# A change to a kernel

A Trainium2 kernel in raw Bass. Each change is traced through the code before it is run; then its result is given, and at the end why.

## The inputs

The reference program's inputs, by name, type and shape:

~~~text
x: float32 [4, 256, 128]
ctx_1024: float32 [4, 1601, 128]
L0_xattn_Wq: float32 [128, 128]
L0_xattn_bq: float32 [128]
L0_xattn_Wk: float32 [128, 128]
L0_xattn_bk: float32 [128]
L0_xattn_Wv: float32 [128, 128]
L0_xattn_bv: float32 [128]
L0_xattn_Wo: float32 [128, 128]
L0_xattn_bo: float32 [128]
L0_ffn_Wr: float32 [8, 128]
L0_ffn_W1: float32 [8, 128, 512]
L0_ffn_b1: float32 [8, 512]
L0_ffn_Wo: float32 [512, 128]
L0_ffn_bo: float32 [128]
L0_ffn_gamma: float32 [128]
L0_ffn_beta: float32 [128]
~~~

## The kernel

This version passes the check below. Parts that the changes do not touch are left out, as marked.

~~~python
from contextlib import ExitStack
import numpy as np
import concourse.bass as bass
from concourse import mybir
F32 = mybir.dt.float32
BF16 = mybir.dt.bfloat16
I32 = mybir.dt.int32
ALU = mybir.AluOpType
ACT = mybir.ActivationFunctionType
AX = mybir.AxisListType
P = 128
B, L, D = 4, 256, 128
NK = 1601
H, DH = 16, 8
TOPK = NK // 2
NI, NE = 512, 8
KC = 13
KR = NK - (KC - 1) * P
QT = L // P
G = 2 * QT
NG = B * H * QT // G
NT = B * H * QT
RING = 3
HR = 8
VD = DH + 1
PART = DH * 3
NSEG = 8
SEG = NK // NSEG
NV = 24
AIM = 8
LEAN = 0.2
SHIFT = 1.0
SLOPE = 1.0 / (2 * NK * 0.4)
STIFF0, STIFF1 = 400.0, 600.0
AIMED = float(NK - 2 * (TOPK - AIM))
XC = 2
XN = 7
XB = 3
BISECT = 48
BIG = 1e30
LOST = 1024.0
MOST = P * (int(LOST) + 1)
QSCALE = float(1.0 / np.sqrt(DH))
def build(nc, x, ctx, ctxT, WqT, bq, WkT, bk, WvT, bv, WoT, bo, WrT, W1, b1, Wf, bf, gamma, beta,
          ident_in, blocks_in, heads_in, ranks_in, firsts_in, adds_in, picks_in, out):
    with ExitStack() as es:
        def sb(name, shape, dt=F32):
            return es.enter_context(nc.sbuf_tensor(name, shape, dt))
        def sem(name):
            return es.enter_context(nc.semaphore(name))
        k_parts = nc.dram_tensor("k_parts", [B * H * PART, NK], BF16).ap()
        q_parts = [nc.dram_tensor(f"q_parts{g}", [B * H * PART, L], BF16).ap() for g in range(3)]
        tops = nc.dram_tensor("tops", [NG, P, G * 2], BF16).ap()
        SN, PN = RING * G * NK, KC * L
        arena = sb("arena", [P, SN + 2 * PN])
        S = arena[:, 0:SN]
        PT = [arena[:, SN + i * PN:SN + (i + 1) * PN].rearrange("p (c q) -> p c q", c=KC) for i in range(2)]
# ... lines 58 to 61 left out
        kst = kst_flat[:].rearrange("p (a k) -> p a k", a=HR)
        qst = sb("qst", [P, HR, L], BF16)
        V_all = sb("V_all", [P, KC, B * H * VD])
        parts = [sb(f"parts{i}", [P, L]) for i in range(2)]
        adds = sb("adds", [P, VD])
        heads_q = sb("heads_q", [P, NG * G * VD])
        cand = sb("cand", [P, G, NSEG * 8])
        top = sb("top", [P, G, NV])
        hit = sb("hit", [P, G, NV - 1])
        pick = sb("pick", [P, 2 * G, NV - 1])
        sums = sb("sums", [P, 2 * G])
        thr4, nxt = sums[:, 0:G], sums[:, G:2 * G]
        found = sb("found", [P, G])
        c_one4 = sb("c_one4", [P, G])
        rank = sb("rank", [P, G])
        seg8 = sb("seg8", [P, G])
        bad = sb("bad", [P, G])
        bad2 = sb("bad2", [P, G])
        badf = sb("badf", [1, 1])
        badi = sb("badi", [1, G + 1], I32)
        mx = sb("mx", [P, 2, G])
        shift = sb("shift", [P, NT])
        unit = sb("unit", [P, NT])
        nunit = sb("nunit", [P, NT])
        base = sb("base", [P, NT])
        trial = sb("trial", [P, NT])
        thr = sb("thr", [P, NT])
        nmax = sb("nmax", [P, NT])
        sgn = [sb(f"sgn{i}", [P, NT]) for i in range(2)]
        c_neg = sb("c_neg", [P, G])
        f_off, w_off, i_off = (sb(n, [P, G]) for n in ("f_off", "w_off", "i_off"))
        slope, goal = sb("slope", [P, G]), sb("goal", [P, G])
        f_at = sb("f_at", [P, G])
        f_lo, f_hi, f_u, gain = (sb(n, [P, QT]) for n in ("f_lo", "f_hi", "f_u", "gain"))
        top_w = sb("top_w", [P, G])
        top_hl = sb("top_hl", [P, G, 2], BF16)
        lo, hi, mid, cnt, keep, w0, w1, w2 = (sb(n, [P, 1]) for n in ("lo", "hi", "mid", "cnt", "keep", "w0", "w1", "w2"))
# ... lines 99 to 102 left out
        firsts = sb("firsts", [P, NE])
        ones = sb("ones", [P, 1])
        wo = sb("wo", [P, D])
        wr = sb("wr", [P, NE])
# ... lines 107 to 109 left out
        ps = es.enter_context(nc.psum_tensor("ps", [P, 8, 512], F32))
        psf = ps[:].rearrange("p a b -> p (a b)")
        used = [0]
        def carve(n, dt=F32):
            a = arena[:, used[0]:used[0] + n]
            used[0] += n
            if dt == BF16:
                a = a.bitcast(BF16)
            return a
        wq, wk, wv, bvb, blocks = (carve(D) for _ in range(5))
        cT = [carve(NK) for _ in range(2)]
# ... lines 121 to 145 left out
        T = QT * P
        def carve_from(slot):
            used[0] = slot * G * NK
        def each(n, m=B):
            return [carve(n) for _ in range(m)]
        def tiles(arr):
            return [a.rearrange("p (t d) -> p t d", t=QT) for a in arr]
        carve_from(2)
        xb = each(T)
# ... lines 155 to 172 left out
        def w1_at(e, c):
            return (V_all[:, e, c * P:c * P + P] if c < 3 else
                    V_all[:, NE + e // 3, e % 3 * P:e % 3 * P + P])
        kfree = kst_flat[:].bitcast(F32)
# ... lines 177 to 224 left out
        s_badr = sem("s_badr")
        s_badc = sem("s_badc")
        s_bad = sem("s_bad")
        s_sel = sem("s_sel")
# ... lines 229 to 258 left out
        s_oc = sem("s_oc")
        s_mk = sem("s_mk")
        s_xm = sem("s_xm")
        s_xu = sem("s_xu")
        s_gl = sem("s_gl")
        s_dn = sem("s_dn")
        s_ads = sem("s_ads")
        s_st2 = sem("s_st2")
        s_sd2 = sem("s_sd2")
        s_fin = sem("s_fin")
        s_out = sem("s_out")
        NW = 6
        NCONST = 9
        ps_parts = ps[:, 7, 0:L]
        ps_heads = ps[:, 7, L:L + QT * VD]
        def ps_x(x):
            return ps[:, 4 + x % XB, :]
        def ps_bad(g):
            return ps_x(g * 2 * XN)[0:1, 0:G]
        CHAIN = [0, 1, 2, 6]
        UP = [0, 0, 4, 0]
        def ps_chain(b):
            return ps[:, CHAIN[b], 0:T]
        def ps_up(b, c):
            return ps[:, UP[b] + c // 2, c % 2 * T:c % 2 * T + T]
        ps_down = ps[:, 7, 0:T]
        ps_mask = ps[:, 2, 0:T]
        def S_at(g, k, a=0, n=NK):
            at = (g % RING * G + k) * NK + a
            return S[:, at:at + n]
        def S_dyn(g, k):
            return S[:, bass.ds(k * NK + g % RING * G * NK, NK)]
        def col(t, n=1):
            return slice(t, t + n)
        def col_dyn(g, k):
            return bass.ds(k + g * G, 1)
        def stages(s):
            return [0 <= s - i < NG for i in range(5)] + [s + 1 < NG]
        block = es.enter_context(nc.Block())
        @block.sync
        def _(sp):
            def column(vec):
                return vec.rearrange("(p a) -> p a", a=1)
            full = (KC - 1) * P
            def stacked(n):
                if n >= HR:
                    sp.wait_ge(s_x, XN * (n - HR + 1))
                if n >= 1:
                    sp.wait_ge(s_stk, 96 * n)
                rows = slice(n * PART, (n + 1) * PART)
                for g in range(3):
                    at = slice(PART * g, PART * (g + 1))
                    sp.dma_start(kst[at, n % HR, :], k_parts[rows, :]).then_inc(s_stk, 16)
                    sp.dma_start(qst[at, n % HR, :], q_parts[g][rows, :]).then_inc(s_stk, 16)
            def highest(g):
                sp.wait_ge(s_tw, g + 1)
                sp.dma_start(tops[g], top_hl[:].rearrange("p k c -> p (k c)")).then_inc(s_tst, 16)
                sp.wait_ge(s_tst, 16 * (g + 1))
                if g >= 1:
                    sp.wait_ge(s_tld, 64 * g)
                for a in range(2):
                    for c in range(2):
                        sp.dma_start(qst[3 * PART + c:3 * PART + c + 1, (g * 2 + a) % HR, :].rearrange("o (t p) -> o t p", p=P),
                                     tops[g].rearrange("p (o k c) -> c o k p", o=1, c=2)[c, :, a * QT:(a + 1) * QT, :],
                                     allow_slow_non_contiguous=True).then_inc(s_tld, 16)
            def inputs(b):
                if b >= 2:
                    sp.wait_ge(s_m, b - 1)
                    sp.wait_ge(s_pxn, b - 1)
                i = b % 2
                sp.dma_start(cT[i], ctxT[b * D:b * D + D, :]).then_inc(s_pin[i], 16)
                sp.dma_start(xin[i], x[b * L:b * L + L, :].rearrange("(t p) d -> p t d", p=P)).then_inc(s_pin[i], 16)
                sp.dma_start(cx[i][:, 0:KC - 1, 0:D],
                             ctx[b * NK:b * NK + full, :].rearrange("(c p) d -> p c d", p=P)).then_inc(s_pin[i], 16)
                sp.dma_start(cx[i][0:KR, KC - 1, 0:D], ctx[b * NK + full:(b + 1) * NK, :]).then_inc(s_pin[i], 16)
# ... lines 334 to 366 left out
            def epilogue_loads(s):
                if s == NG - 1:
                    sp.wait_ge(s_av, NT // QT // B * (B - 1))
                    sp.dma_start(V_all[:, 0:NE, 0:3 * P], W1[:, :, 0:3 * P].rearrange("e d n -> d e n")).then_inc(s_ew, 16)
                    for e in range(0, NE, 3):
                        n = min(3, NE - e)
                        sp.dma_start(V_all[:, NE + e // 3, 0:n * P].rearrange("p (e n) -> p e n", e=n),
                                     W1[e:e + n, :, 3 * P:].rearrange("e d n -> d e n")).then_inc(s_ew, 16)
                if s == NG:
                    sp.wait_ge(s_msk, G * (NG - RING + 1))
                    for b in range(B):
                        sp.dma_start(xb[b].rearrange("p (n d) -> p n d", n=QT),
                                     x[b * T:b * T + T, :].rearrange("(n p) d -> p n d", p=P)).then_inc(s_ex, 16)
                    sp.dma_start(b1s[0:NE, :], b1).then_inc(s_ew, 16)
                    sp.wait_ge(s_x, 2 * XN * (NG - 2))
                    sp.dma_start(picks, picks_in).then_inc(s_epk, 16)
                if s == NG + 2:
                    sp.wait_ge(s_msk, NT)
                    for dst, src in ((bfb, bf), (gab, gamma), (beb, beta)):
                        sp.dma_start(dst, src.rearrange("(a d) -> a d", a=1).broadcast_to([P, D])).then_inc(s_late, 16)
                if s == NG + 1:
                    sp.wait_ge(s_msk, G * (NG - RING + 2))
                    sp.dma_start(wfs, Wf.rearrange("(c p) d -> p c d", p=P)).then_inc(s_ew, 16)
            for s in range(NG + 4):
                on = stages(s)
                if on[1]:
                    highest(s - 1)
                if on[5]:
                    stacked(2 * s + 2)
                    stacked(2 * s + 3)
                else:
                    epilogue_loads(s)
            for b in range(B):
                sp.wait_ge(s_fin, b + 1)
                sp.dma_start(out[b * T:b * T + T, :].rearrange("(n p) d -> p n d", p=P),
                             ey[b].rearrange("p (n d) -> p n d", n=QT)).then_inc(s_out, 16)
            sp.wait_ge(s_out, 16 * B)
        @block.gpsimd
        def _(pool):
            for i in range(2):
                pool.memset(cx[i][:, :, D:D + 1], 1.0)
            pool.memset(ones[:], 1.0)
            pool.memset(eps5[:], 1e-5)
            pool.memset(eps12[:], 1e-12)
            pool.memset(c_one4[:], 1.0)
            pool.memset(c_neg[:], -1.0)
            pool.memset(V_all[:].rearrange("p c (a d) -> p (c a) d", d=VD)[:, :, DH:VD], 1.0)
            pool.drain().then_inc(s_cset1, 1)
            pool.memset(kst_flat[64:P, :], 1.0)
            pool.drain().then_inc(s_cset, 1)
            def highest(g):
                c = col(g * G, G)
                pool.wait_ge(s_nm, g + 1)
                if g >= 1:
                    pool.wait_ge(s_tst, 16 * g)
                pool.tensor_tensor(top_w[:], nmax[:, c], shift[:, c], ALU.add)
                pool.drain()
                pool.tensor_copy(top_hl[:, :, 0], top_w[:])
                pool.drain()
                pool.tensor_tensor(top_hl[:, :, 1], top_w[:], top_hl[:, :, 0], ALU.subtract).then_inc(s_tw, 1)
            def weigh(f, stiff):
                pool.tensor_tensor(i_off[:], f, f, ALU.mult)
                pool.drain()
                pool.tensor_scalar(i_off[:], i_off[:], stiff, None, ALU.add)
                pool.drain()
                pool.tensor_tensor(i_off[:], i_off[:], c_neg[:], ALU.pow)
                pool.drain()
                pool.tensor_tensor(w_off[:], f, i_off[:], ALU.mult)
                pool.drain()
            def first_step(g, h):
                pool.wait_ge(s_cnt[0], G * g + (h + 1) * QT)
                for j in range(QT):
                    t = g * G + h * QT + j
                    pool.tensor_scalar(trial[:, col(t)], sgn[0][:, col(t)], nunit[:, col(t)], base[:, col(t)],
                                       ALU.mult, ALU.add).then_inc(s_thr[1], 1)
            def after_first(g):
                pool.tensor_scalar(f_off[:], sgn[0][:, col(g * G, G)], -1.0, AIMED, ALU.mult, ALU.add)
                pool.drain()
                weigh(f_off[:], STIFF0)
            def gains(f, h):
                for j in range(QT):
                    k = h * QT + j
                    pool.tensor_scalar(gain[:, col(j)], f[:, col(k)], w_off[:, col(k)], 1.0, ALU.mult, ALU.add)
            def second_step(g, h):
                pool.wait_ge(s_cnt[1], G * g + (h + 1) * QT)
                c, k = col(g * G + h * QT, QT), col(h * QT, QT)
                pool.tensor_scalar(f_at[:, k], sgn[1][:, c], -1.0, AIMED, ALU.mult, ALU.add)
                pool.drain()
                gains(f_at, h)
                pool.tensor_tensor(f_u[:], f_at[:, k], unit[:, c], ALU.mult)
                pool.drain()
                pool.tensor_scalar(gain[:], gain[:], 0.4, 2.2, ALU.max, ALU.min)
                pool.drain()
                for j in range(QT):
                    t = g * G + h * QT + j
                    pool.tensor_scalar(trial[:, col(t)], f_u[:, col(j)], gain[:, col(j)], trial[:, col(t)],
                                       ALU.mult, ALU.add).then_inc(s_thr[2], 1)
                pool.tensor_tensor(slope[:, k], gain[:], unit[:, c], ALU.mult)
                pool.drain()
            def after_second(g):
                pool.tensor_tensor(goal[:], trial[:, col(g * G, G)], unit[:, col(g * G, G)], ALU.add)
                weigh(f_at[:], STIFF1)
            def third_step(g, h):
                pool.wait_ge(s_cnt[2], G * g + (h + 1) * QT)
                c, k = col(g * G + h * QT, QT), col(h * QT, QT)
                pool.tensor_scalar(f_off[:, k], sgn[0][:, c], -1.0, AIMED, ALU.mult, ALU.add)
                pool.tensor_scalar(f_lo[:], sgn[0][:, c], LEAN - 1, AIMED * (1 - LEAN), ALU.mult, ALU.add)
                pool.tensor_scalar(f_hi[:], sgn[0][:, c], -1 - LEAN, AIMED * (1 + LEAN), ALU.mult, ALU.add)
                pool.drain()
                gains(f_off, h)
                for j in range(QT):
                    pool.tensor_scalar(f_u[:, col(j)], f_lo[:, col(j)], f_hi[:, col(j)], slope[:, col(h * QT + j)],
                                       ALU.max, ALU.mult)
                pool.drain()
                pool.tensor_scalar(gain[:], gain[:], 0.4, 2.2, ALU.max, ALU.min)
                pool.drain()
                for j in range(QT):
                    t = g * G + h * QT + j
                    pool.tensor_scalar(trial[:, col(t)], f_u[:, col(j)], gain[:, col(j)], goal[:, col(h * QT + j)],
                                       ALU.mult, ALU.add).then_inc(s_thr[3], 1)
            def settle(g):
                n = NV - 1
                pool.wait_ge(s_top, g + 1)
                pool.tensor_tensor(hit[:], ranks[:].unsqueeze(1).broadcast_to([P, G, n]),
                                   rank[:].unsqueeze(2).broadcast_to([P, G, n]), ALU.subtract)
                pool.tensor_tensor(bad2[:], top[:, :, 1], trial[:, col(g * G, G)], ALU.subtract)
                pool.drain()
                pool.tensor_scalar(hit[:], hit[:], 0.0, None, ALU.is_equal)
                pool.tensor_scalar(bad2[:], bad2[:], 0.0, None, ALU.is_lt)
                pool.drain()
                pool.tensor_tensor(pick[:, 0:G, :], hit[:], top[:, :, 0:n], ALU.mult)
                pool.tensor_tensor(pick[:, G:2 * G, :], hit[:], top[:, :, 1:n + 1], ALU.mult)
                pool.drain()
                while n > 3:
                    m = (n + 1) // 2
                    pool.tensor_tensor(pick[:, :, 0:n - m], pick[:, :, 0:n - m], pick[:, :, m:n], ALU.add)
                    pool.drain()
                    n = m
                pool.tensor_tensor(pick[:, :, 0], pick[:, :, 0], pick[:, :, 1], ALU.add)
                pool.drain()
                pool.tensor_tensor(sums[:], pick[:, :, 0], pick[:, :, 2], ALU.add)
                pool.drain()
                pool.tensor_tensor(bad[:], seg8[:], thr4, ALU.subtract)
                pool.tensor_scalar(found[:], thr4, 0.0, None, ALU.is_gt)
                pool.tensor_tensor(thr[:, col(g * G, G)], thr4, c_one4[:], ALU.mult)
                pool.tensor_tensor(nxt, nxt, thr4, ALU.subtract)
                pool.drain()
                pool.tensor_scalar(bad[:], bad[:], 0.0, None, ALU.is_lt)
                pool.tensor_scalar(nxt, nxt, 0.0, None, ALU.is_equal)
                pool.drain()
                pool.tensor_tensor(bad[:], bad[:], bad2[:], ALU.mult)
                pool.drain()
                pool.tensor_tensor(bad[:], bad[:], found[:], ALU.mult)
                pool.drain()
                pool.tensor_scalar(bad[:], bad[:], -LOST, LOST, ALU.mult, ALU.add)
                pool.drain()
                pool.tensor_tensor(bad[:], bad[:], nxt, ALU.add).then_inc(s_badr, 1)
            pool.wait_ge(s_st0, B)
            for s in range(NG + 4):
                on = stages(s)
                if on[1]:
                    first_step(s - 1, 0)
                    first_step(s - 1, 1)
                    after_first(s - 1)
                    highest(s - 1)
                if s == NG:
                    pool.wait_ge(s_ex, 16 * B)
                    for h in range(B):
                        pool.tensor_tensor(xb[h].rearrange("p (n d) -> p n d", n=QT),
                                           xb[h].rearrange("p (n d) -> p n d", n=QT),
                                           bob[:].unsqueeze(1).broadcast_to([P, QT, D]), ALU.add).then_inc(s_exb, 1)
                if on[1]:
                    second_step(s - 1, 0)
                    second_step(s - 1, 1)
                    after_second(s - 1)
                    third_step(s - 1, 0)
                    third_step(s - 1, 1)
                if on[2]:
                    settle(s - 2)
                if s == NG:
                    pool.wait_ge(s_epk, 16)
                    pool.tensor_copy(picks_b, picks).then_inc(s_epb, 1)
            pool.wait_ge(s_late, 48)
            for h in range(B):
                pool.wait_ge(s_xn, h + 1)
                for dst, src, vec in ((xnb, xn2, bfb), (x1b, x1, beb)):
                    pool.tensor_tensor(dst[h].rearrange("p (n d) -> p n d", n=QT),
                                       src[h].rearrange("p (n d) -> p n d", n=QT),
                                       vec.unsqueeze(1).broadcast_to([P, QT, D]), ALU.add).then_inc(s_ads, 1)
        @block.scalar
        def _(act):
            act.wait_ge(s_cset1, 1)
            act.wait_ge(s_w, 16 * NW)
            for b in range(B + 1):
                if b < B:
# ... lines 562 to 580 left out
            def count(g, r, k):
                t = g * G + k
                if r == 0:
                    if k == 0 and g >= 1:
                        act.wait_ge(s_cnt[3], G * g)
                    act.wait_ge(s_ev, t + 1)
                else:
                    act.wait_ge(s_thr[r], t + 1)
                act.activation(signs[:, k, :], S_at(g, k), ACT.Sign, bias=trial[:, col(t)], scale=-1.0,
                               accum_out=sgn[r % 2][:, col(t)]).then_inc(s_cnt[r], 1)
            def weights(g, i):
                x = g * 2 * XN + i
                h, j = i // XN, i % XN
                if j == 0 and g >= 1:
                    act.wait_ge(s_av, (g - 1) * 2 + h + 1)
                act.wait_ge(s_x, x + 1)
                n, m = (XC, P) if j < XN - 1 else (KC - XC * j, KR)
                act.activation(PT[h][0:m, XC * j:XC * j + n, :],
                               ps_x(x)[0:m, 0:n * L].rearrange("p (c q) -> p c q", c=n), ACT.Exp).then_inc(s_exp, 1)
            def copy_parts(g, h):
                n = g * 2 + h
                act.wait_ge(s_av, n + 1)
                if n >= 2:
                    act.wait_ge(s_cb, n - 1)
                act.activation(parts[h][:], ps_parts, ACT.Copy).then_inc(s_pt, 1)
            def heads_out(g, h):
                n = g * 2 + h
                act.wait_ge(s_cb, n + 1)
                act.activation(heads_q[:, n * QT * VD:(n + 1) * QT * VD], ps_heads, ACT.Copy).then_inc(s_ao, 1)
            def heads_back(h):
                act.wait_ge(s_hb, h + 1)
                act.activation(ecnT[h], ps_chain(h), ACT.Copy).then_inc(s_hc, 1)
            def deviation(h):
                act.wait_ge(s_st1, h + 1)
                act.activation(estd[h], eag[h][:, :, 1], ACT.Sqrt, bias=eps5[:]).then_inc(s_sd1, 1)
            def normed_T(h):
                act.wait_ge(s_xt, h + 1)
                act.activation(xnT2[h], ps_chain(h), ACT.Copy).then_inc(s_xc, 1)
            def choice_T(h):
                act.wait_ge(s_ot, h + 1)
                act.activation(oneT_b[h], ps_chain(h)[0:NE, :], ACT.Copy)
                act.activation(oneT[h], ps_chain(h)[0:NE, :], ACT.Copy).then_inc(s_oc, 1)
            def gelu(h):
                act.wait_ge(s_xu, NE * (h + 1))
                for c in range(NI // P):
                    act.activation(hT[h][:, c, :], ps_up(h, c), ACT.Gelu).then_inc(s_gl, 1)
            def last_deviation(h):
                act.wait_ge(s_st2, h + 1)
                act.activation(estd[h], eag[h][:, :, 1], ACT.Sqrt, bias=eps12[:]).then_inc(s_sd2, 1)
            def early_parts(s, k):
                for b in range(B - 1):
                    if (s, k) == (NG, 1):
                        heads_back(b)
                    if (s, k) == (NG, 2):
                        deviation(b)
                    if (s, k) == (NG, 3):
                        normed_T(b)
                    if (s, k) == (NG + 1, 0):
                        choice_T(b)
                if (s, k) == (NG + 3, 0):
                    gelu(0)
            for s in range(NG + 4):
                on = stages(s)
                def counts(r, h):
                    if on[1]:
                        for k in range(h * QT, h * QT + QT):
                            count(s - 1, r, k)
                def exps(first, last):
                    if on[3]:
                        for i in range(first, last):
                            weights(s - 3, i)
# ... lines 652 to 689 left out
        def _(pe):
            pe.wait_ge(s_w, 16 * NW)
            def values(b, first, last, done):
                if first == 0:
                    pe.wait_ge(s_pin[b % 2], 64 * (b // 2 + 1))
                    if b > 0:
                        pe.wait_ge(s_vbc, b)
                else:
                    pe.wait_ge(s_vac, b + 1)
                for c in range(first, last):
                    m = P if c < KC - 1 else KR
                    mm = pe.matmul(ps[0:m, 4 + (c - first) // 4, (c - first) % 4 * D:(c - first) % 4 * D + D],
                                   cT[b % 2][:, c * P:c * P + m], wv, start=True, stop=True)
                mm.then_inc(done, 1)
            def keys(b, first):
                if b > 0:
                    pe.wait_ge(s_kc, b)
                for c in range(first, first + 2):
                    n = min(512, NK - 512 * c)
                    mm = pe.matmul(ps[:, c, 0:n], wk, cT[b % 2][:, 512 * c:512 * c + n], start=True, stop=True)
                if first == 2:
                    mm.then_inc(s_k, 1)
            def moments_by_k(b):
                pe.wait_ge(s_mc, b + 1)
                pe.matmul(ps[:, 7, 0:D], gram[:, 0:D], wk, start=True, stop=True)
                pe.matmul(ps[0:1, 7, D:2 * D], gram[:, D:D + 1], wk, start=True, stop=True)
                pe.matmul(ps[:, 7, 2 * D:2 * D + 1], wk, gram[:, D:D + 1], start=True, stop=True).then_inc(s_mk2, 1)
            def covariance(b):
                pe.wait_ge(s_mk2c, b + 1)
                pe.matmul(ps[:, 7, 0:D], wk, t1, start=True, stop=False)
                pe.matmul(ps[:, 7, 0:D], krow[0:1, :], nkrow[0:1, :], start=False, stop=True).then_inc(s_cv, 1)
            def spread(b):
                pe.wait_ge(s_cvc, b + 1)
                pe.wait_ge(s_qp, b + 1)
                pe.matmul(ps[:, 6, 0:L], cov, qf[b % 2], start=True, stop=True).then_inc(s_z, 1)
            def variance(b):
                pe.wait_ge(s_zc, b + 1)
                for t in range(QT):
                    q = slice(t * P, t * P + P)
                    pe.matmul(ps[:, 7, t * 32:t * 32 + H], zq[:, q], heads1[:], start=True, stop=True)
                    mm = pe.matmul(ps[:, 7, t * 32 + H:t * 32 + 2 * H], qf[b % 2][:, q], mb, start=True, stop=True)
                mm.then_inc(s_vm, 1)
            def queries(b):
# ... lines 733 to 736 left out
                if b == 0:
                    pe.wait_ge(s_cset1, 1)
                else:
                    pe.wait_ge(s_vmc, b)
                for c in range(KC):
                    m = P if c < KC - 1 else KR
                    mm = pe.matmul(ps[:, 7, 0:D + 1], cx[b % 2][0:m, c, 0:D], cx[b % 2][0:m, c, :],
                                   start=(c == 0), stop=(c == KC - 1))
                mm.then_inc(s_m, 1)
                pe.wait_ge(s_pxc, b + 1)
                pe.matmul(ps[:, 6, 0:L], wq, xnT, start=True, stop=True).then_inc(s_q, 1)
            for b in range(B + 1):
                if b < B:
# ... lines 750 to 767 left out
            def weights(g, i):
                x = g * 2 * XN + i
                h, j = i // XN, i % XN
                n = g * 2 + h
                if i == 0:
# ... lines 773 to 777 left out
                for c in range(XC * j, min(XC * j + XC, KC)):
                    m = P if c < KC - 1 else KR
                    q = (c - XC * j) * L
                    pe.matmul(ps_x(x)[0:m, q:q + L], kst[0:3 * PART + 2, n % HR, c * P:c * P + m],
                              qst[0:3 * PART + 2, n % HR, :], start=True, stop=False)
                    for t in range(QT):
                        mm = pe.matmul(ps_x(x)[0:m, q + t * P:q + t * P + P], drop[h * QT + t][:, c * P:c * P + m],
                                       ident_b[:], start=False, stop=(t == QT - 1))
                mm.then_inc(s_x, 1)
            def values_of(g, h):
                n = g * 2 + h
                pe.wait_ge(s_exp, (n + 1) * XN)
                if n >= 1:
                    pe.wait_ge(s_ao, n)
                else:
                    pe.wait_ge(s_pz, 1)
                for c in range(KC):
                    m = P if c < KC - 1 else KR
                    at = c % 4 * 32
                    mm = pe.matmul(ps_parts[at:at + VD, :], V_all[0:m, c, n * VD:n * VD + VD], PT[h][0:m, c, :],
                                   start=(c < 4), stop=(c >= KC - 4))
                mm.then_inc(s_av, 1)
            def add_parts(g, h):
                n = g * 2 + h
                pe.wait_ge(s_pt, n + 1)
                for t in range(QT):
                    mm = pe.matmul(ps_heads[:, t * VD:t * VD + VD], parts[h][:, t * P:t * P + P], adds[:],
                                   start=True, stop=True)
                mm.then_inc(s_cb, 1)
            def marks(g):
                pe.wait_ge(s_badr, g + 1)
                if g >= 1:
                    pe.wait_ge(s_exp, g * 2 * XN - XB + 1)
                pe.matmul(ps_bad(g), ones[:], bad[:], start=True, stop=True).then_inc(s_badc, 1)
            def scores(s, k):
                t = s * G + k
                n = s * 2 + k // QT
                if k % QT == 0:
                    pe.wait_ge(s_stk, 96 * (n + 1))
                if t >= 1:
                    pe.wait_ge(s_ev, t)
                for a in range(0, NK, 512):
                    m = min(512, NK - a)
                    mm = pe.matmul(psf[:, a:a + m], qst[0:3 * PART, n % HR, k % QT * P:k % QT * P + P],
                                   kst[0:3 * PART, n % HR, a:a + m], start=True, stop=True)
                mm.then_inc(s_sc, 1)
            def heads_back(h):
                pe.wait_ge(s_hn, h + 1)
                if h == 3:
                    pe.wait_ge(s_exp, 2 * XN * NG)
                for t in range(QT):
                    mm = pe.transpose(ps_chain(h)[:, t * P:t * P + P], ecn[h][:, t * P:t * P + P], ident[:])
                mm.then_inc(s_hb, 1)
            def project(h):
                pe.wait_ge(s_hc, h + 1)
                for t in range(QT):
                    mm = pe.matmul(ps_chain(h)[:, t * P:t * P + P], ecnT[h][:, t * P:t * P + P], wo[:],
                                   start=True, stop=True)
                mm.then_inc(s_wo, 1)
            def normed_T(h):
                pe.wait_ge(s_xn, h + 1)
                for t in range(QT):
                    mm = pe.transpose(ps_chain(h)[:, t * P:t * P + P], xn2[h][:, t * P:t * P + P], ident[:])
                mm.then_inc(s_xt, 1)
            def route(h):
                pe.wait_ge(s_xc, h + 1)
                for t in range(QT):
                    mm = pe.matmul(ps_chain(h)[:, t * NE:t * NE + NE], xnT2[h][:, t * P:t * P + P], wr[:],
                                   start=True, stop=True)
                mm.then_inc(s_rt, 1)
            def choice_T(h):
                pe.wait_ge(s_one, h + 1)
                for t in range(QT):
                    mm = pe.transpose(ps_chain(h)[0:NE, t * P:t * P + P], eone[h][:, t, :], ident[:])
                mm.then_inc(s_ot, 1)
            def mask(h, e):
                if h + e == 0:
                    pe.wait_ge(s_epb, 1)
                if e == 0:
                    pe.wait_ge(s_oc, max(h + 1, 3))
                if h + e > 0:
                    pe.wait_ge(s_xm, h * NE + e)
                pe.matmul(ps_mask, picks_b[:, e * P:e * P + P], oneT_b[h], start=True, stop=True).then_inc(s_mk, 1)
            def up(h, e):
                if e == 0:
# ... lines 863 to 866 left out
                    if h == 2:
                        pe.wait_ge(s_exp, 2 * XN * NG)
                    if h == 3:
                        pe.wait_ge(s_gl, 2 * NI // P)
# ... lines 871 to 880 left out
            def down(h):
                pe.wait_ge(s_gl, NI // P * (h + 1))
                if h == 0:
                    pe.wait_ge(s_ao, 2 * NG)
                else:
                    pe.wait_ge(s_st2, h)
                for t in range(QT):
                    for c in range(NI // P):
                        mm = pe.matmul(ps_down[:, t * P:t * P + P], hT[h][:, c, t * P:t * P + P], wfs[:, c, :],
                                       start=(c == 0), stop=(c == NI // P - 1))
                mm.then_inc(s_dn, 1)
            def early_parts(s, k):
                for b in range(B - 1):
                    if (s, k) == (NG, 0):
                        heads_back(b)
                    if (s, k) == (NG, 1):
                        project(b)
                    if (s, k) == (NG, 2):
                        normed_T(b)
                    if (s, k) == (NG, 3):
                        route(b)
                if (s, k) == (NG + 1, 0):
                    for b in range(B - 1):
                        choice_T(b)
                if s == NG + 1 and k > 0:
                    up(0, k - 1)
                if s == NG + 2:
                    up(0, 3 + k)
                if (s, k) == (NG + 3, 0):
                    up(0, 7)
            scores(0, 0)
            for s in range(NG + 4):
                on = stages(s)
                def exps(first, last):
                    if on[3]:
                        for i in range(first, last):
                            weights(s - 3, i)
                if on[4]:
                    values_of(s - 4, 1)
                if on[4]:
                    add_parts(s - 4, 1)
                if on[3]:
                    marks(s - 3)
                exps(0, 3)
                if on[0]:
                    scores(s, 1)
                exps(3, 6)
                if s >= NG:
                    early_parts(s, 0)
                if on[0]:
                    scores(s, 2)
                exps(6, 9)
                if s >= NG:
                    early_parts(s, 1)
                if on[3]:
                    values_of(s - 3, 0)
                if on[0]:
                    scores(s, 3)
                exps(9, 12)
                if on[3]:
                    add_parts(s - 3, 0)
                if s >= NG:
                    early_parts(s, 2)
                exps(12, 14)
                if on[5]:
                    scores(s + 1, 0)
                if s >= NG:
                    early_parts(s, 3)
            down(0)
            up(1, 0)
            heads_back(3)
            up(1, 1)
            project(3)
            up(1, 2)
            up(1, 3)
            normed_T(3)
# ... lines 957 to 969 left out
        def _(dve):
            dve.wait_ge(s_cset1, 1)
            def x_statistics(b):
                dve.wait_ge(s_pin[b % 2], 64 * (b // 2 + 1))
                for t in range(QT):
                    dve.bn_stats(stats[:, t, :], xin[b % 2][:, t, :])
                dve.drain()
                for t in range(QT):
                    ins = dve.bn_aggr(agg[:, t, :], stats[:, t, :])
                ins.then_inc(s_pst, 1)
            def norm_x(b):
                dve.wait_ge(s_psd, b + 1)
                dve.reciprocal(rstd, rstd)
                dve.drain()
                for t in range(QT):
                    ins = dve.tensor_scalar(xn[:, t, :], xin[b % 2][:, t, :], agg[:, t, 0:1], rstd[:, t:t + 1],
                                            ALU.subtract, ALU.mult)
                ins.then_inc(s_pxn, 1)
# ... lines 988 to 1000 left out
            def copy_moments_by_k(b):
                dve.wait_ge(s_mk2, b + 1)
                dve.tensor_copy(t1, ps[:, 7, 0:D])
                dve.tensor_copy(krow[0:1, :], ps[0:1, 7, D:2 * D])
                dve.tensor_scalar(nkrow[0:1, :], ps[0:1, 7, D:2 * D], -1.0, None, ALU.mult)
                dve.tensor_tensor(kb, ps[:, 7, 2 * D:2 * D + 1], bkc[:], ALU.add)
                dve.drain()
                dve.tensor_scalar(mb, heads1[:], kb, None, ALU.mult).then_inc(s_mk2c, 1)
            def mask_covariance(b):
                dve.wait_ge(s_cv, b + 1)
                dve.tensor_tensor(cov, ps[:, 7, 0:D], blocks, ALU.mult).then_inc(s_cvc, 1)
            def copy_spread(b):
                dve.wait_ge(s_z, b + 1)
                dve.tensor_tensor(zq, ps[:, 6, 0:L], qf[b % 2], ALU.mult).then_inc(s_zc, 1)
            def copy_variance(b):
                dve.wait_ge(s_vm, b + 1)
                st = ps[:, 7, 0:QT * 32].rearrange("p (t s) -> p t s", t=QT)
                dve.tensor_copy(mean, st[:, :, H:2 * H])
                dve.tensor_scalar(var, st[:, :, 0:H], 0.0, None, ALU.max).then_inc(s_vmc, 1)
            def search_starts(b):
                dve.wait_ge(s_sg, b + 1)
                c = bass.ds(b * H * QT, H * QT)
                by_t = lambda arr: arr[:, c].rearrange("p (h t) -> p t h", t=QT)
                dve.tensor_scalar(by_t(unit), sig, SLOPE, None, ALU.mult)
                dve.tensor_scalar(by_t(nunit), sig, -SLOPE, None, ALU.mult)
                dve.tensor_scalar(by_t(base), sig, SHIFT + SLOPE * AIMED, None, ALU.mult)
                dve.tensor_scalar(by_t(trial), sig, SHIFT, None, ALU.mult)
                dve.scalar_tensor_tensor(by_t(shift), sig, SHIFT, mean, ALU.mult, ALU.subtract).then_inc(s_st0, 1)
            def key_residual(b, i):
                if i == 0:
                    dve.wait_ge(s_kc, b + 1)
                    dve.tensor_tensor(kres, kf[b % 2], kp[b % 2][0], ALU.subtract).then_inc(s_kr, 1)
                else:
                    dve.wait_ge(s_k1, b + 1)
                    dve.tensor_tensor(kp[b % 2][2], kres, kp[b % 2][1], ALU.subtract).then_inc(s_kp, 1)
            def query_parts(b):
                dve.wait_ge(s_m, b + 1)
                dve.tensor_scalar(gram, ps[:, 7, 0:D + 1], 1.0 / NK, None, ALU.mult).then_inc(s_mc, 1)
                dve.wait_ge(s_q, b + 1)
                if b >= 2:
# ... lines 1041 to 1081 left out
            def select(g, k):
                t = g * G + k
                dve.wait_ge(s_cnt[3], t + 1)
                sc = S_at(g, k)
                dve.scalar_tensor_tensor(y[k % 2][:], sc, trial[:, col(t)], sc, ALU.is_le, ALU.mult)
            def candidates(k):
                dve.drain()
                for i in range(NSEG):
                    e = (i + 1) * SEG if i < NSEG - 1 else NK
                    dve.max(cand[:, k, 8 * i:8 * i + 8], y[k % 2][:, i * SEG:e])
# ... lines 1092 to 1107 left out
            def bisect(g, k):
# ... lines 1109 to 1120 left out
                with dve.Fori(0, BISECT):
                    dve.tensor_tensor(mid[:], lo[:], hi[:], ALU.add)
                    dve.drain()
                    dve.tensor_scalar(mid[:], mid[:], 0.5, None, ALU.mult)
                    dve.drain()
                    dve.tensor_scalar(y[0][:], sc, mid[:], None, ALU.is_ge, ALU.add, accum_out=cnt[:])
                    dve.drain()
                    dve.tensor_scalar(keep[:], cnt[:], TOPK - 0.5, None, ALU.is_ge)
                    dve.drain()
                    dve.tensor_scalar(w0[:], keep[:], 1.0, BIG, ALU.subtract, ALU.mult)
# ... lines 1131 to 1140 left out
            def break_tie(g, k, above, under):
                sc = S_dyn(g, k)
                dve.tensor_scalar(y[0][:], sc, hi[:], None, above, ALU.add, accum_out=cnt[:])
                dve.drain()
                dve.tensor_scalar(keep[:], cnt[:], -1.0, float(TOPK), ALU.mult, ALU.add)
# ... lines 1146 to 1158 left out
            def by_tile(a):
                return a.rearrange("p (n d) -> p n d", d=D)
            def divide(h):
                a = h * H * QT
                dve.drain()
                dve.wait_ge(s_ao, 2 * NG // B * (h + 1))
                hq = heads_q[:, a * VD:(a + H * QT) * VD].rearrange("p (a t d) -> p t a d", t=QT, d=VD)
                dve.reciprocal(rz[h].rearrange("p (t a) -> p t a", t=QT), hq[:, :, :, DH])
                dve.drain()
                for t in range(QT):
                    ins = dve.tensor_tensor(ecn[h][:, t * P:t * P + P].rearrange("p (a d) -> p a d", d=DH),
                                            hq[:, t, :, 0:DH],
                                            rz[h][:, t * H:t * H + H].unsqueeze(2).broadcast_to([P, H, DH]), ALU.mult)
                ins.then_inc(s_hn, 1)
            def statistics(src, h):
                for t in range(QT):
                    dve.bn_stats(est[h][:, t, :], src[h][:, t * P:t * P + P])
                dve.drain()
                for t in range(QT):
                    ins = dve.bn_aggr(eag[h][:, t, :], est[h][:, t, :])
                return ins
            def residual(h):
                dve.wait_ge(s_exb, h + 1)
                dve.wait_ge(s_wo, h + 1)
                dve.tensor_tensor(x1[h], ps_chain(h), xb[h], ALU.add)
                dve.drain()
                statistics(x1, h).then_inc(s_st1, 1)
            def norm(h):
                dve.wait_ge(s_sd1, h + 1)
                dve.reciprocal(estd[h], estd[h])
                dve.drain()
                for t in range(QT):
                    q = slice(t * P, t * P + P)
                    ins = dve.tensor_scalar(xn2[h][:, q], x1[h][:, q], eag[h][:, t, 0:1], estd[h][:, t:t + 1],
                                            ALU.subtract, ALU.mult)
                ins.then_inc(s_xn, 1)
            def choose(h):
                logits = ps_chain(h)[:, 0:QT * NE].rearrange("p (t e) -> p t e", e=NE)
                top1 = emx[h].unsqueeze(2).broadcast_to([P, QT, NE])
                dve.wait_ge(s_rt, h + 1)
                dve.tensor_reduce(emx[h], logits, AX.X, ALU.max)
                dve.drain()
                dve.tensor_tensor(elog[h], logits, top1, ALU.is_equal)
                dve.drain()
                dve.tensor_tensor(elog[h], elog[h], firsts[:].unsqueeze(1).broadcast_to([P, QT, NE]), ALU.mult)
                dve.drain()
                dve.tensor_reduce(emx[h], elog[h], AX.X, ALU.max)
                dve.drain()
                dve.tensor_tensor(eone[h], elog[h], top1, ALU.is_equal).then_inc(s_one, 1)
            def tokens(h, e):
                if h * NE + e >= 2:
                    dve.wait_ge(s_xu, h * NE + e - 1)
                dve.wait_ge(s_mk, h * NE + e + 1)
                dve.wait_ge(s_xc, h + 1)
                dve.tensor_tensor(xm[e % 2][:, 0:T], ps_mask, xnT2[h], ALU.mult).then_inc(s_xm, 1)
            def add_up(h):
                dve.wait_ge(s_ads, 2 * h + 2)
                dve.wait_ge(s_dn, h + 1)
                dve.tensor_tensor(ey[h], ps_down, xnb[h], ALU.add)
                dve.drain()
                statistics(ey, h).then_inc(s_st2, 1)
# ... lines 1220 to 1233 left out
            def early_parts(s, k):
                for b in range(B - 1):
                    if (s, k) == (NG, 0):
                        divide(b)
                    if (s, k) == (NG, 1):
                        residual(b)
                    if (s, k) == (NG, 2):
                        norm(b)
                    if (s, k) == (NG + 1, 0):
                        choose(b)
                if s == NG + 1 and k > 0:
                    tokens(0, k - 1)
                if s == NG + 2:
                    tokens(0, 3 + k)
                if (s, k) == (NG + 3, 0):
                    tokens(0, 7)
            def evict(s, k):
                t = s * G + k
                if s >= RING:
                    dve.wait_ge(s_msk, t - RING * G + 1)
                dve.wait_ge(s_sc, t + 1)
                dve.tensor_scalar(S_at(s, k), psf[:, 0:NK], shift[:, col(t)], None,
                                  ALU.add, ALU.max, accum_out=mx[:, s % 2, col(k)]).then_inc(s_ev, 1)
            def highest(s):
                dve.drain()
                dve.tensor_scalar(nmax[:, col(s * G, G)], mx[:, s % 2, :], -1.0, None, ALU.mult).then_inc(s_nm, 1)
            def verify(g):
                dve.wait_ge(s_badc, g + 1)
                dve.tensor_copy(badi[:, 0:G], ps_bad(g))
                dve.tensor_reduce(badf[:], ps_bad(g), AX.X, ALU.add)
                dve.drain()
                dve.tensor_copy(badi[:, G:G + 1], badf[:])
                dve.drain()
                rows = dve.value_load(badi[0:1, G:G + 1], min_val=0, max_val=G * MOST)
                with dve.If(rows > 0):
                    with dve.Fori(0, G) as k:
                        mine = dve.value_load(badi[0:1, bass.ds(k, 1)], min_val=0, max_val=MOST)
                        with dve.If(mine >= int(LOST)):
                            bisect(g, k)
                            break_tie(g, k, ALU.is_ge, ALU.is_lt)
                        with dve.Else():
                            with dve.If(mine > 0):
                                dve.tensor_copy(lo[:], thr[:, col_dyn(g, k)])
                                dve.tensor_copy(hi[:], thr[:, col_dyn(g, k)])
                                dve.drain()
                                break_tie(g, k, ALU.is_gt, ALU.is_le)
            def mask(g, k):
                if g >= 1:
                    dve.wait_ge(s_x, (2 * (g - 1) + k // QT + 1) * XN)
                dve.tensor_scalar(drop[k][:], S_at(g, k), thr[:, col(g * G + k)], -BIG,
                                  ALU.is_lt, ALU.mult).then_inc(s_msk, 1)
            for s in range(NG + 4):
# ... lines 1286 to 1318 left out
                if on[0]:
                    evict(s, 3)
                    highest(s)
                if s >= NG:
                    early_parts(s, 3)
# ... lines 1324 to 1346 left out
def kernel(**inputs):
# ... lines 1348 to 1352 left out
    arrays = {
# ... lines 1354 to 1363 left out
        "ident": np.eye(P, dtype=np.float32),
        "blocks": (head_of[:, None] == head_of[None, :]).astype(np.float32),
        "heads": (head_of[:, None] == np.arange(H)[None, :]).astype(np.float32),
        "ranks": np.tile(np.arange(1, NV, dtype=np.float32), (P, 1)),
        "firsts": np.tile(np.arange(NE, 0, -1, dtype=np.float32), (P, 1)),
        "adds": np.tile(np.eye(32, VD, dtype=np.float32), (4, 1)),
# ... lines 1370 to 1372 left out
    for name in arrays:
        arrays[name] = np.ascontiguousarray(arrays[name])
        args.append(nc.dram_tensor(f"in_{name}", arrays[name].shape, F32, kind="ExternalInput").ap())
    args.append(nc.dram_tensor("out", (B * L, D), F32, kind="ExternalOutput").ap())
    build(nc, *args)
    r = run(nc, [{f"in_{k}": v for k, v in arrays.items()}], core_ids=[0])
    return r.results[0]["out"].reshape(B, L, D)
~~~

## The check

Each version is built for the chip and then run in the instruction-level simulator with its race detector on. The run must end, and the outputs must be finite and agree with the reference within bounds. A version can fail by a data race, a semaphore race, a deadlock, NaN or inf, wrong values, a read of memory that it has not written, or a refusal by the build. The simulator fills memory that was never written with NaN and refuses most reads of bytes that still belong to an earlier tile.

## Change 1, to the kernel above

~~~diff
--- before.py
+++ after.py
@@ -77,7 +77,6 @@
         seg8 = sb("seg8", [P, G])
         bad = sb("bad", [P, G])
         bad2 = sb("bad2", [P, G])
-        badf = sb("badf", [1, 1])
         badi = sb("badi", [1, G + 1], I32)
         mx = sb("mx", [P, 2, G])
         shift = sb("shift", [P, NT])
@@ -274,7 +273,7 @@
         def ps_x(x):
             return ps[:, 4 + x % XB, :]
         def ps_bad(g):
-            return ps_x(g * 2 * XN)[0:1, 0:G]
+            return ps_x(g * 2 * XN)[0:1, 0:G + 1]
         CHAIN = [0, 1, 2, 6]
         UP = [0, 0, 4, 0]
         def ps_chain(b):
@@ -389,12 +388,12 @@
                     sp.dma_start(wfs, Wf.rearrange("(c p) d -> p c d", p=P)).then_inc(s_ew, 16)
             for s in range(NG + 4):
                 on = stages(s)
-                if on[1]:
-                    highest(s - 1)
                 if on[5]:
                     stacked(2 * s + 2)
                     stacked(2 * s + 3)
-                else:
+                if on[1]:
+                    highest(s - 1)
+                if not on[5]:
                     epilogue_loads(s)
             for b in range(B):
                 sp.wait_ge(s_fin, b + 1)
@@ -424,14 +423,15 @@
                 pool.tensor_copy(top_hl[:, :, 0], top_w[:])
                 pool.drain()
                 pool.tensor_tensor(top_hl[:, :, 1], top_w[:], top_hl[:, :, 0], ALU.subtract).then_inc(s_tw, 1)
-            def weigh(f, stiff):
-                pool.tensor_tensor(i_off[:], f, f, ALU.mult)
-                pool.drain()
-                pool.tensor_scalar(i_off[:], i_off[:], stiff, None, ALU.add)
-                pool.drain()
-                pool.tensor_tensor(i_off[:], i_off[:], c_neg[:], ALU.pow)
-                pool.drain()
-                pool.tensor_tensor(w_off[:], f, i_off[:], ALU.mult)
+            def weigh(f, stiff, h):
+                k = col(h * QT, QT)
+                pool.tensor_tensor(i_off[:, k], f[:, k], f[:, k], ALU.mult)
+                pool.drain()
+                pool.tensor_scalar(i_off[:, k], i_off[:, k], stiff, None, ALU.add)
+                pool.drain()
+                pool.tensor_tensor(i_off[:, k], i_off[:, k], c_neg[:, k], ALU.pow)
+                pool.drain()
+                pool.tensor_tensor(w_off[:, k], f[:, k], i_off[:, k], ALU.mult)
                 pool.drain()
             def first_step(g, h):
                 pool.wait_ge(s_cnt[0], G * g + (h + 1) * QT)
@@ -439,10 +439,11 @@
                     t = g * G + h * QT + j
                     pool.tensor_scalar(trial[:, col(t)], sgn[0][:, col(t)], nunit[:, col(t)], base[:, col(t)],
                                        ALU.mult, ALU.add).then_inc(s_thr[1], 1)
-            def after_first(g):
-                pool.tensor_scalar(f_off[:], sgn[0][:, col(g * G, G)], -1.0, AIMED, ALU.mult, ALU.add)
-                pool.drain()
-                weigh(f_off[:], STIFF0)
+            def after_first(g, h):
+                k = col(h * QT, QT)
+                pool.tensor_scalar(f_off[:, k], sgn[0][:, col(g * G + h * QT, QT)], -1.0, AIMED, ALU.mult, ALU.add)
+                pool.drain()
+                weigh(f_off, STIFF0, h)
             def gains(f, h):
                 for j in range(QT):
                     k = h * QT + j
@@ -463,9 +464,10 @@
                                        ALU.mult, ALU.add).then_inc(s_thr[2], 1)
                 pool.tensor_tensor(slope[:, k], gain[:], unit[:, c], ALU.mult)
                 pool.drain()
-            def after_second(g):
-                pool.tensor_tensor(goal[:], trial[:, col(g * G, G)], unit[:, col(g * G, G)], ALU.add)
-                weigh(f_at[:], STIFF1)
+            def after_second(g, h):
+                c, k = col(g * G + h * QT, QT), col(h * QT, QT)
+                pool.tensor_tensor(goal[:, k], trial[:, c], unit[:, c], ALU.add)
+                weigh(f_at, STIFF1, h)
             def third_step(g, h):
                 pool.wait_ge(s_cnt[2], G * g + (h + 1) * QT)
                 c, k = col(g * G + h * QT, QT), col(h * QT, QT)
@@ -525,9 +527,14 @@
             for s in range(NG + 4):
                 on = stages(s)
                 if on[1]:
-                    first_step(s - 1, 0)
-                    first_step(s - 1, 1)
-                    after_first(s - 1)
+                    for h in range(2):
+                        first_step(s - 1, h)
+                        after_first(s - 1, h)
+                    second_step(s - 1, 0)
+                    second_step(s - 1, 1)
+                    for h in range(2):
+                        after_second(s - 1, h)
+                        third_step(s - 1, h)
                     highest(s - 1)
                 if s == NG:
                     pool.wait_ge(s_ex, 16 * B)
@@ -535,12 +542,6 @@
                         pool.tensor_tensor(xb[h].rearrange("p (n d) -> p n d", n=QT),
                                            xb[h].rearrange("p (n d) -> p n d", n=QT),
                                            bob[:].unsqueeze(1).broadcast_to([P, QT, D]), ALU.add).then_inc(s_exb, 1)
-                if on[1]:
-                    second_step(s - 1, 0)
-                    second_step(s - 1, 1)
-                    after_second(s - 1)
-                    third_step(s - 1, 0)
-                    third_step(s - 1, 1)
                 if on[2]:
                     settle(s - 2)
                 if s == NG:
@@ -808,7 +809,10 @@
                 pe.wait_ge(s_badr, g + 1)
                 if g >= 1:
                     pe.wait_ge(s_exp, g * 2 * XN - XB + 1)
-                pe.matmul(ps_bad(g), ones[:], bad[:], start=True, stop=True).then_inc(s_badc, 1)
+                pe.matmul(ps_bad(g)[:, 0:G], ones[:], bad[:], start=True, stop=True)
+                for k in range(G):
+                    mm = pe.matmul(ps_bad(g)[:, G:G + 1], ones[:], bad[:, k:k + 1], start=(k == 0), stop=(k == G - 1))
+                mm.then_inc(s_badc, 1)
             def scores(s, k):
                 t = s * G + k
                 n = s * 2 + k // QT
@@ -932,10 +936,10 @@
                 exps(6, 9)
                 if s >= NG:
                     early_parts(s, 1)
+                if on[0]:
+                    scores(s, 3)
                 if on[3]:
                     values_of(s - 3, 0)
-                if on[0]:
-                    scores(s, 3)
                 exps(9, 12)
                 if on[3]:
                     add_parts(s - 3, 0)
@@ -1259,10 +1263,7 @@
                 dve.tensor_scalar(nmax[:, col(s * G, G)], mx[:, s % 2, :], -1.0, None, ALU.mult).then_inc(s_nm, 1)
             def verify(g):
                 dve.wait_ge(s_badc, g + 1)
-                dve.tensor_copy(badi[:, 0:G], ps_bad(g))
-                dve.tensor_reduce(badf[:], ps_bad(g), AX.X, ALU.add)
-                dve.drain()
-                dve.tensor_copy(badi[:, G:G + 1], badf[:])
+                dve.tensor_copy(badi[:], ps_bad(g))
                 dve.drain()
                 rows = dve.value_load(badi[0:1, G:G + 1], min_val=0, max_val=G * MOST)
                 with dve.If(rows > 0):
~~~

### Trace

1. Hunks in order.
 - `badf` removed.
 - `ps_bad(g)` widened from `[0:1, 0:4]` to `[0:1, 0:5]`, in bank 4 + 14g%3.
 - sync: `highest(s-1)` moves behind both `stacked` calls. This touches `s_tw`, `s_tst`, `s_tld`, `qst` and `tops`.
 - gpsimd: `weigh`, `after_first` and `after_second` are split by half `h`. This touches `i_off`, `w_off`, `f_off` and `goal`.
 - gpsimd loop: all three steps run first, then `highest`, then the `xb` add (`s_ex`, `s_exb`).
 - `marks`: one matmul becomes five, with `s_badc` on the last.
 - PE: `scores(s, 3)` goes before `values_of(s-3, 0)`.
 - `verify`: one copy of five columns, with no reduce.

2. Constants: NT = 128, G = 4, NG = 32, XN = 7, PART = 24, HR = 8.

3. Sync order: does `stacked(2s+3)` wait on something that `highest(s-1)` feeds? It waits `s_x >= 7*(2s-4)`, which is all weights through group s-3. The tops of group s-3 were loaded at sync stage s-2. At s = 5, `stacked(13)` wants `s_x >= 42`, groups 0 to 2, whose tops were loaded by stage 3. At s = 30 it wants 392, groups up to 27, loaded by stage 28. From s = 31 `on[5]` is false, and `highest` still precedes `epilogue_loads`. No cycle arises here.

4. May the late tops DMA hit a `qst` slot in use? It writes rows 72 and 73 of slot `(2g+a)%8`. The last readers are weights of n-8, and `stacked(n)` already made sync wait for `XN*(n-7)`. The newly issued `stacked` DMAs write rows 0 to 71 of slots (2s+2)%8 and (2s+3)%8, disjoint from the tops slots 2s-2 and 2s-1. The per-semaphore waits `96 * n`, `16*(g+1)` and `64*g` are unchanged, so increments of two batches do not mix.

5. gpsimd's `highest(g)` waits `16*g` on `s_tst`. At g = s-1 that is sync's `highest(s-2)`, placed in sync stage s-1. That one needs `s_tw >= s-1`, from gpsimd stage s-1, and `s_x >= 14*(s-3)`, group s-4, which gpsimd's own later work does not feed. `top_hl` is still protected by that wait.

6. Half-wise `after_first`: with h = 0 it reads `sgn[0]` columns 4g and 4g+1, after `s_cnt[0] >= 4g+2` in `first_step`. Can the r = 2 count overwrite them early? It waits `s_thr[2]`, incremented in `second_step`, behind the drains of `weigh`. `f_off` was last read by `gains(f_off, h)` of the previous group, followed by `pool.drain()`.

7. Half-wise `after_second`: both `second_step` calls end in a drain, so `trial`, `slope` and `f_at` are settled. With h = 0, `goal[:, 0:2]` is written, then the drains in `weigh` pass. `third_step(g,0)` reads `goal[:,0:2]` and `w_off[:,0:2]`. Its undrained tail reads `f_u`, `gain` and `goal[:,0:2]` and writes `trial` of half 0.
 Next, `after_second(g,1)` reads `trial` of half 1 and writes `goal[:,2:4]`, `i_off[:,2:4]` and `w_off[:,2:4]`, all disjoint. Its drains then clear the tail before `third_step(g,1)` rewrites `gain`. The values are the same arithmetic as before, column by column.

8. `marks`: is the five-column output legal, and do the flags hold? `ones` is [128,1] and `bad[:, k:k+1]` is [128,1], so each extra matmul writes [1,1] fp32 in the same bank. The first, with `start=(k == 0)`, clears the written bits of the bank in quadrant 0. The Trainium skill's PSUM page says bits are cleared and data are not, so columns 0 to 3 keep their sums. Matmuls k = 1..3 then add into column 4, whose bit k = 0 set. No other group is open between them on this queue.

9. Bank reuse: `s_exp >= 14g-2` covers x = 14g-3, the previous user of the bank, for all five matmuls. `settle` rewrites `bad` only after `s_top`. The matmuls finish in program order, so `s_badc` on the last covers all. The DVE lines that raise `s_top` are left out, but the extra reads end before the same `s_badc` as before.

10. `verify`: `badi` is [1,5] and `ps_bad(g)` is [1,5]. The values are integers: at most 128*1025 = 131200 per column and 524800 for the sum, below 2^24 and equal to the bound `G * MOST`. A drain stands before `value_load`. All five columns are written first. The removed reduce carried no wait, and printed code has no other use of `badf`.

11. PE swap: `scores(s,3)` waits `s_ev >= 4s+3`, which is `evict(s,2)`. Does that need `values_of(s-3,0)`? `evict` waits on masks of group s-3, made by DVE itself, and on `s_sc`. Those masks wait for `s_x` of group s-4. ACT's `copy_parts(s-3,0)` waits `s_av` a little longer, but stage-s evictions do not consume it in printed lines. Banks 0 to 3 and bank 7 are separate. DVE's stage order is left out in part; the selected group s-2 has its `s_cnt[3]` from ACT stage s-1.

12. The moved `xb` add at s = 32 has the longest new chain. Sync's `highest(31)` waits `s_tw >= 32`, now raised after `third_step(31,1)`, which needs `s_cnt[2] >= 128`. Only then does sync issue the `xb` loads (`s_ex`), and gpsimd raises `s_exb` later still. DVE `residual` at (32,1) waits `s_exb`, ACT `deviation` at (32,2) waits `s_st1`, and PE `normed_T` at (32,2) waits `s_xn`.
 Question: does ACT reach its r = 2 counts before `deviation`? If `deviation` came first, ACT would wait for itself through gpsimd.

13. What printed lines say of step 12. The loads always waited `s_msk >= 4*30`, so DVE must issue all masks of group 29 before `residual`; PE weights of group 29 are therefore not starved of `drop` by the blocked DVE. PE has issued weights 0 to 11 before `normed_T` blocks, so ACT can run twelve exponentials. `heads_back` and `project` do not need `s_exb`. Counts 0 to 2 of group 31 need only evictions from stage 31 and gpsimd's thresholds.
 ACT's interleaving of `counts(r, h)` with `early_parts(s, k)` is left out. Four count rounds and four parts suggest part 2 comes at or after round 2, which would be free of a cycle, but no visible line closes it.

14. Other uses at s = 32: `s_epk` waits `s_x >= 420`, needing weights 12 and 13 of group 29, which follow `normed_T` on PE. gpsimd waits on it after the `xb` add, as before. `settle(30)` stays behind the add, and the add no longer stands between the threshold steps.

15. Weighing. The arithmetic, drains, PSUM flags and buffer reuse close on printed lines. The riskiest new access is the column-4 accumulation beside finished columns 0 to 3; it is closed by bit-only clearing and by `s_badc` on the last matmul. The remaining doubt is a deadlock at stage 32, if ACT places `deviation` ahead of its last r = 2 counts. Nothing printed shows that order, so the forecast is a pass with that reservation.

Verdict before the run: it passes the check (chance of passing: 72 in 100).

### Result

The version passed the check. It also gave the right result on a Trainium2 chip.

## Why change 1 passed

A near version deadlocked:

~~~text
DeadlockException: Deadlock detected!
simulate(): machine quiescent with 28 timeline(s) still parked — deadlock:
  core 0 I-12882: parked on SemWait { wait: SyncWait { sync_type: semaphore, id: 155, ant_name: Some("s_exp"), wait_mode: sem_ge_imm, wait_value: Some(410), wait_reg: None }, receive_overhead_ns: 29 }
  core 0 I-21073: parked on SemWait { wait: SyncWait { sync_type: semaphore, id: 169, ant_name: Some("s_exb"), wait_mode: sem_ge_imm, wait_value: Some(1), wait_reg: None }, receive_overhead_ns: 11 }
[cut]
~~~

From that version to this one:

~~~diff
--- before.py
+++ after.py
@@ -531,4 +531,10 @@
                         first_step(s - 1, h)
                         after_first(s - 1, h)
+                    second_step(s - 1, 0)
+                    second_step(s - 1, 1)
+                    for h in range(2):
+                        after_second(s - 1, h)
+                        third_step(s - 1, h)
+                    highest(s - 1)
                 if s == NG:
                     pool.wait_ge(s_ex, 16 * B)
@@ -537,11 +543,4 @@
                                            xb[h].rearrange("p (n d) -> p n d", n=QT),
                                            bob[:].unsqueeze(1).broadcast_to([P, QT, D]), ALU.add).then_inc(s_exb, 1)
-                if on[1]:
-                    second_step(s - 1, 0)
-                    second_step(s - 1, 1)
-                    for h in range(2):
-                        after_second(s - 1, h)
-                        third_step(s - 1, h)
-                    highest(s - 1)
                 if on[2]:
                     settle(s - 2)
~~~

The fragile place is stage s = 32 (NG), where gpsimd and sync wait on each other's work. Sync runs `highest(31)`, which waits `s_tw >= 32`. Only then does `epilogue_loads(32)` issue the `xb` loads that raise `s_ex`. Gpsimd stops at `pool.wait_ge(s_ex, 16 * B)`. The version passes because `highest(s - 1)`, which raises `s_tw`, now precedes that wait.

In the near version the second and third steps and `highest` stood after it. Gpsimd then waited for loads that sync could not issue, and sync waited for `s_tw` that gpsimd could not raise. The `s_thr[2]` increments of group 31 were stuck behind the same wait.

The message shows two victims. The wait `s_exb >= 1` is likely `residual(0)` on DVE, since the `xb` add never ran. The wait `s_exp >= 410` is likely PE's weights 6 of group 29 (406 + 6 - 2), with ACT probably stopped at a round-2 count. The gpsimd and sync waits are not among the lines shown; they follow from the code.

The kernel before the change called `highest` between `after_first` and the `s_ex` wait, which protected it. The rule comes from the code: each queue issues in order, so an increment another queue needs must precede a wait on that queue's later work.

The trace in hindsight. The forecast was right. Step 12 decided it: it followed `s_tw >= 32`, then the `xb` loads, then `s_exb`, in that order. It did not state that the reverse order on gpsimd closes a cycle, and step 15 named the column-4 accumulation as the riskiest access instead. The pass settles the doubt of steps 13 and 15: ACT does not put `deviation` ahead of a count it needs. Step 13 guessed at ACT's left-out interleaving; steps 9 and 11 also touched left-out DVE lines.

To carry over. When work on one queue moves across a wait, list every increment it carries and check whether the queue that satisfies the wait must first receive one, above all in the epilogue stage where an extra wait appears.
